# A change to a kernel

A Trainium2 kernel in raw Bass. Each change is traced through the code before it is run; then its result is given, and at the end why.

## The inputs

From the reference program:

~~~python
kernel_name = 'mk_gnn_ffn_d4_gnn_r32_854a38'
~~~

The reference program's inputs, by name, type and shape:

~~~text
x: float32 [3125, 256]
src: int32 [53125]
dst: int32 [53125]
edge_attr_2: float32 [53125, 2]
node_vec1: float32 [3125, 1]
L0_gnn_W1_l: float32 [256, 256]
L0_gnn_W1_r: float32 [256, 256]
L0_gnn_b1: float32 [256]
L0_gnn_W2_l: float32 [256, 256]
L0_gnn_W2_r: float32 [256, 256]
L0_gnn_b2: float32 [256]
L0_ffn_W_fx: float32 [256, 512]
L0_ffn_b_fx: float32 [512]
L0_ffn_W_x: float32 [256, 512]
L0_ffn_b_x: float32 [512]
L0_ffn_W_slice: float32 [64, 64]
L0_ffn_b_slice: float32 [64]
L0_ffn_W_q: float32 [64, 64]
L0_ffn_W_k: float32 [64, 64]
L0_ffn_W_v: float32 [64, 64]
L0_ffn_W_out: float32 [512, 256]
L0_ffn_b_out: float32 [256]
L0_ffn_temperature: float32 [1, 8, 1, 1]
L1_gnn_W1: float32 [256, 256]
L1_gnn_b1: float32 [256]
L1_gnn_W2: float32 [256, 256]
L1_gnn_b2: float32 [256]
L1_gnn_W3: float32 [256, 256]
L1_gnn_b3: float32 [256]
L1_ffn_gamma: float32 [256]
L1_ffn_beta: float32 [256]
L1_ffn_Wr: float32 [256, 8]
L1_ffn_br: float32 [8]
L1_ffn_W1: float32 [8, 256, 512]
L1_ffn_b1: float32 [8, 512]
L1_ffn_W2: float32 [8, 512, 256]
L1_ffn_b2: float32 [8, 256]
L2_gnn_W1: float32 [512, 256]
L2_gnn_b1: float32 [256]
L2_gnn_W2: float32 [1024, 256]
L2_gnn_b2: float32 [256]
L2_gnn_gamma: float32 [256]
L2_gnn_beta: float32 [256]
L2_ffn_Wr: float32 [256, 8]
L2_ffn_br: float32 [8]
L2_ffn_W1: float32 [8, 256, 512]
L2_ffn_b1: float32 [8, 512]
L2_ffn_W2: float32 [8, 512, 256]
L2_ffn_b2: float32 [8, 256]
L2_ffn_gamma: float32 [256]
L2_ffn_beta: float32 [256]
L3_gnn_w1_l: float32 [256, 256]
L3_gnn_w1_r: float32 [256, 256]
L3_gnn_b1: float32 [256]
L3_gnn_w2_l: float32 [256, 256]
L3_gnn_w2_r: float32 [256, 256]
L3_gnn_b2: float32 [256]
L3_ffn_Wr: float32 [256, 8]
L3_ffn_br: float32 [8]
L3_ffn_W1: float32 [8, 256, 256]
L3_ffn_b1: float32 [8, 256]
L3_ffn_g1: float32 [8, 256]
L3_ffn_be1: float32 [8, 256]
L3_ffn_m1: float32 [8, 256]
L3_ffn_v1: float32 [8, 256]
L3_ffn_W2: float32 [8, 256, 256]
L3_ffn_b2: float32 [8, 256]
L3_ffn_g2: float32 [8, 256]
L3_ffn_be2: float32 [8, 256]
L3_ffn_m2: float32 [8, 256]
L3_ffn_v2: float32 [8, 256]
L3_ffn_Wo: float32 [8, 256, 256]
L3_ffn_bo: float32 [8, 256]
~~~

## The kernel

This version passes the check below. Parts that the changes do not touch are left out, as marked.

~~~python
from contextlib import ExitStack, contextmanager
from math import ceil
import numpy as np
import concourse.bass as bass
from concourse import mybir
F32 = mybir.dt.float32
F32R = mybir.dt.float32r
F16 = mybir.dt.float16
BF16 = mybir.dt.bfloat16
I32 = mybir.dt.int32
U32 = mybir.dt.uint32
ALU = mybir.AluOpType
# ... lines 13 to 17 left out
D = 256
P = 128
KD = D // P
# ... lines 21 to 23 left out
CH = 392
NCH = 8
NP = CH * NCH
HALF = NP // 2
PARTS = 2
WIN = 16
KEYS = NT * WIN
AW = NP + WIN // 2
BIG = 4 * AW + 16384
DT = 112
NDT = HALF // DT
# ... lines 35 to 37 left out
EU = 16
SLOTS = 8
AHEAD = 4
PAD_DST = 1 << 20
NE = 8
H1 = 512
HEADS = 8
G = 64
# ... lines 46 to 62 left out
class Machine:
    def __init__(self, nc, stack, ins, out):
# ... lines 65 to 69 left out
        self.degree = sb("degree", [P, AW])
# ... lines 71 to 82 left out
        self.mean_of = sb("mean_of", [P, P])
        self.count = sb("count", [P, P])
        self.zeros = sb("zeros", [P, AW // 8], BF16)
        self.pick = sb("pick", [NE, NE, P])
        self.vecs = sb("vecs", [P, NVEC])
        self.eps = sb("eps", [P, 2])
        self.small = sb("small", [P, 320])
# ... lines 90 to 95 stand in the diff
    def place_activations(self):
        self.yT = self.sb("activations", [P, KD, NP])
        self.xT = self.sb("residual", [P, KD, NP])
    @contextmanager
    def room(self, words=BIG, split=0):
        with ExitStack() as stack:
# ... lines 102 to 105 left out
            else:
                self.gathered = stack.enter_context(self.nc.sbuf_tensor(f"gathered{self.rooms}", [P, SLOTS, D], F32))
# ... lines 108 to 110 left out
    def vec(self, name, i=None):
        at, n = VECS[name]
        return self.vecs[:, at:at + n] if i is None else self.vecs[:, at + i:at + i + 1]
    def part(self, at, *shape):
        n = int(np.prod(shape))
        v = self.big[:, at:at + n]
        if len(shape) == 2:
            v = v.rearrange("p (a b) -> p a b", a=shape[0])
        if len(shape) == 3:
            v = v.rearrange("p (a b c) -> p a b c", a=shape[0], b=shape[1])
        return v
# ... lines 122 to 124 left out
    REG = 4 * AW
@contextmanager
def phase(m, *names):
# ... lines 128 to 130 left out
        block = stack.enter_context(m.nc.Block())
# ... lines 132 to 134 left out
                def _(eng):
                    eng.nop()
        @block.sync
        def _(sp):
            for s in stale:
                sp.sem_clear(s)
# ... lines 141 to 145 left out
        before, m.stale = m.stale, []
# ... lines 147 to 152 left out
class Steps:
    def __init__(self, eng, sem):
        self.eng, self.sem, self.n = eng, sem, 0
    def __call__(self, ins):
        ins.then_inc(self.sem, 1)
        self.n += 1
        self.eng.wait_ge(self.sem, self.n)
def tile_at(i, u, width, per):
    return ds(i * (width * per) + u * width, width)
def setup(m, lo, key):
# ... lines 163 to 173 left out
    with phase(m, "loaded", "pool_step", "dst_ready", "base_ready", "dve_step") as \
            (block, loaded, pool_step, dst_ready, base_ready, dve_step):
        @block.sync
        def _(sp):
            sp.dma_start(dst, ins["dst"]).then_inc(loaded, 16)
            sp.dma_start(m.src[:, :], ins["src"]).then_inc(loaded, 16)
            sp.dma_start(m.edge_w[:, 0:EG], ins["edge_w"]).then_inc(loaded, 16)
            sp.dma_start(m.vecs[:, :], ins["vecs"]).then_inc(loaded, 16)
            sp.wait_ge(loaded, 64)
# ... lines 183 to 205 left out
        def _(act):
            act.wait_ge(loaded, 64)
            act.wait_ge(pool_step, 1)
            nc.scalar.activation(m.edge_abs[:, :], m.edge_w[:, :], ACT.Abs)
        @block.vector
        def _(dve):
            step = Steps(dve, dve_step)
            dve.wait_ge(loaded, 64)
# ... lines 214 to 237 left out
def build_counts(m, counts, lo, key, hot):
# ... lines 239 to 247 left out
        def _(pool):
            nc.gpsimd.memset(counts[:, NT // 2:, :], 0.0).then_inc(cleared, 1)
        @block.scalar
        def _(act):
            with act.Fori(0, EG // EU) as i:
                for h in range(2):
                    act.wait_ge(key_made, i * EU + h * SLOTS + 1)
                    nc.scalar.copy(m.base_cols[:, h, :], m.base[:, ds(i * EU + h * SLOTS, SLOTS)])
                    nc.scalar.copy(key_cols[:, h, :], key[:, ds(i * EU + (h + 1) * SLOTS, SLOTS)]).then_inc(staged, 1)
# ... lines 257 to 304 left out
    degree = m.degree[:, 0:NP]
    with phase(m, "stored", "ones_ready", "multiplied", "taken", "spans_ready", "dve_step") as \
            (block, stored, ones_ready, multiplied, taken, spans_ready, dve_step):
        @block.sync
        def _(sp):
            for h in range(2):
                for t in range(0, NT, 5):
                    sp.dma_start(m.counts[h, t:t + 5].rearrange("t p n -> p t n"),
                                 counts[0:TP, t:t + 5, h * HALF:(h + 1) * HALF]).then_inc(stored, 16)
            sp.wait_ge(stored, 16 * 10)
        @block.tensor
        def _(pe):
            pe.wait_ge(ones_ready, 1)
            for c in range(NCH):
                for t in range(NT):
                    last = nc.tensor.matmul(m.banks[c][:, 0:CH], ones, counts[:, t, c * CH:(c + 1) * CH],
                                            start=t == 0, stop=t == NT - 1)
                last.then_inc(multiplied, 1)
        @block.gpsimd
        def _(pool):
            nc.gpsimd.memset(ones, 1.0).then_inc(ones_ready, 1)
            pool.wait_ge(taken, 1)
            nc.gpsimd.partition_all_reduce(m.spans[:, 1:2], m.spans[:, 0:1], P, RMAX).then_inc(spans_ready, 1)
        @block.vector
        def _(dve):
# ... lines 330 to 334 left out
            nc.vector.tensor_reduce(m.spans[:, 2:3], degree, AX, ALU.max).then_inc(taken, 1)
# ... lines 336 to 345 left out
def general_sums(m, weighted=False):
    nc, ins = m.nc, m.ins
    nw = 3 if weighted else 1
    W = nw * DT
# ... lines 350 to 355 left out
    block_sums, acc, rows = reg(W), reg(3 * W).rearrange("p (f n) -> p f n", f=3), reg(D)
    if not weighted:
        hi, lo, back = reg(W // 2).bitcast(BF16), reg(W // 2).bitcast(BF16), reg(W)
    with phase(m, "loaded", "dve_step") as (block, loaded, dve_step):
        @block.sync
        def _(sp):
            sp.dma_start(raw.bitcast(I32), ins["dst"]).then_inc(loaded, 16)
        @block.vector
        def _(dve):
            nc.vector.tensor_copy(src_f, m.src[:, :])
            dve.wait_ge(loaded, 16)
            nc.vector.tensor_copy(rel, raw.bitcast(I32))
    with nc.Fori(0, 2) as h, nc.Fori(0, NDT) as j:
        with phase(m) as (block,):
            @block.vector
            def _(dve):
                nc.vector.tensor_copy(src_rel, src_f)
                nc.vector.memset(acc, 0.0)
        with nc.Fori(0, NT) as t:
            with phase(m, "made", "multiplied", "dve_step", "acc_ready", "block_ready", "rows_loaded", "stored") as \
                    (block, made, multiplied, dve_step, acc_ready, block_ready, rows_loaded, stored):
                @block.sync
                def _(sp):
                    if weighted:
                        sp.dma_start(rows[0:TP, :], m.table[ds(t * TP, TP), :]).then_inc(rows_loaded, 16)
                    else:
                        sp.wait_ge(block_ready, 2)
                        for of, to in ((hi, m.counts), (lo, m.counts_rest)):
                            sp.dma_start(to[ds(h, 1), ds(t, 1), :, ds(j * DT, DT)].rearrange("a b p n -> p (a b n)"),
                                         of[0:TP, :]).then_inc(stored, 16)
                        sp.wait_ge(stored, 32)
# ... lines 387 to 445 left out
def load_rows(m, rows, to):
    nc = m.nc
    stage = m.part(0, TU, D)
    with phase(m, "row_free", "transposed", *[f"row_loaded{u}" for u in range(TU)], "evacuated") as \
            (block, row_free, transposed, *row_loaded, evacuated):
        @block.sync
        def _(sp):
            with sp.Fori(0, NT // TU) as i:
                for u in range(TU):
                    sp.wait_ge(transposed, i * TU + u + 1)
                    sp.dma_start(stage[0:TP, u, :], rows[ds(i * (TU * TP) + u * TP, TP), :])\
                        .then_inc(row_loaded[u], 16)
        @block.gpsimd
        def _(pool):
            nc.gpsimd.memset(to[:, :, N:NP], 0.0)
        @block.tensor
        def _(pe):
            pe.sem_inc(transposed, TU)
            with pe.Fori(0, NT // TU) as i:
                for u in range(TU):
                    pe.wait_ge(row_loaded[u], i * 16 + 16)
# ... lines 467 to 472 left out
        def _(dve):
            dve.sem_inc(evacuated, TU)
            with dve.Fori(0, NT // TU) as i:
                for u in range(TU):
                    dve.wait_ge(transposed, i * TU + u + 1 + TU)
                    nc.vector.tensor_copy(to[:, :, tile_at(i, u, TP, TU)],
                                          m.banks[u][:, 0:KD * TP].rearrange("p (k n) -> p k n", k=KD))\
                        .then_inc(evacuated, 1)
def store_rows(m, of, rows):
    nc = m.nc
    cols = m.part(0, TU, KD, TP)
    tile = m.part(TU * KD * TP, TU, D)
    with phase(m, "staged", "transposed", *[f"row_stored{u}" for u in range(TU)], "evacuated") as \
            (block, staged, transposed, *row_stored, evacuated):
        @block.scalar
        def _(act):
            with act.Fori(0, NT // TU) as i:
                for u in range(TU):
                    act.wait_ge(transposed, i * TU + u + 1)
                    nc.scalar.copy(cols[:, u, :, :], of[:, :, tile_at(i, u, TP, TU)]).then_inc(staged, 1)
# ... lines 493 to 504 left out
        def _(dve):
            dve.sem_inc(evacuated, TU)
            with dve.Fori(0, NT // TU) as i:
                for u in range(TU):
                    dve.wait_ge(transposed, i * TU + u + 1 + TU)
                    dve.wait_ge(row_stored[u], i * 16 + 16)
                    nc.vector.tensor_copy(tile[0:TP, u, :], m.banks[u][0:TP, 0:D]).then_inc(evacuated, 1)
        @block.sync
        def _(sp):
            for u in range(TU):
                sp.sem_inc(row_stored[u], 16)
            with sp.Fori(0, NT // TU) as i:
                for u in range(TU):
                    sp.wait_ge(evacuated, i * TU + u + 1 + TU)
                    sp.dma_start(rows[ds(i * (TU * TP) + u * TP, TP), :], tile[0:TP, u, :])\
# ... lines 520 to 549 stand in the diff
            with act.Fori(0, NCH // LU) as i:
                for u in range(LU):
                    act.wait_ge(centred, i * LU + u + 1 + LU)
                    act.wait_ge(var_ready, i * LU + u + 1)
                    nc.scalar.activation(squares[:, u, :, :], to[:, :, tile_at(i, u, CH, LU)], ACT.Square)\
                        .then_inc(squared, 1)
                for u in range(LU):
                    act.wait_ge(var_ready, i * LU + u + 1 + LU)
                    act.wait_ge(normed, i * LU + u + 1)
                    nc.scalar.activation(root[:, u, :], m.banks[LU + u][:, 0:CH], ACT.Sqrt, bias=m.eps[:, 0:1])\
                        .then_inc(root_ready, 1)
        @block.vector
        def _(dve):
            dve.sem_inc(centred, LU)
# ... lines 564 to 570 stand in the diff
                                                       ALU.subtract)
                    last.then_inc(centred, 1)
                for u in range(LU):
                    cols = tile_at(i, u, CH, LU)
                    dve.wait_ge(root_ready, i * LU + u + 1 + LU)
                    nc.vector.reciprocal(root[:, u, :], root[:, u, :]).then_inc(dve_step, 1)
                    dve.wait_ge(dve_step, i * LU + u + 1)
                    dve.wait_ge(squared, i * LU + u + 1)
                    for k in range(KD):
                        last = nc.vector.tensor_tensor(to[:, k, cols], to[:, k, cols], root[:, u, :], ALU.mult)
                    last.then_inc(normed, 1)
                    if gamma:
                        dve.wait_ge(normed, i * LU + u + 1 + LU)
                        for k in range(KD):
                            last = nc.vector.tensor_scalar(to[:, k, cols], to[:, k, cols], m.vec(gamma, k),
                                                           m.vec(beta, k), ALU.mult, ALU.add)
                        last.then_inc(scaled, 1)
                    if add_to is not None:
                        dve.wait_ge(scaled, i * LU + u + 1)
                        for k in range(KD):
                            nc.vector.tensor_tensor(add_to[:, k, cols], add_to[:, k, cols], to[:, k, cols], ALU.add)
def turn_rows(m, of):
    nc = m.nc
    cols = m.part(0, TU, KD, TP)
    rows = row_tiles(m)
    with phase(m, "staged", "transposed", "evacuated") as (block, staged, transposed, evacuated):
        @block.scalar
        def _(act):
            with act.Fori(0, NT // TU) as i:
                for u in range(TU):
                    act.wait_ge(transposed, i * TU + u + 1)
                    nc.scalar.copy(cols[:, u, :, :], of[:, :, tile_at(i, u, TP, TU)]).then_inc(staged, 1)
# ... lines 603 to 614 left out
        def _(dve):
            dve.sem_inc(evacuated, TU)
            with dve.Fori(0, NT // TU) as i:
                for u in range(TU):
                    dve.wait_ge(transposed, i * TU + u + 1 + TU)
                    nc.vector.tensor_copy(one_tile(rows, i, u), m.banks[u][0:TP, 0:D]).then_inc(evacuated, 1)
# ... lines 621 to 626 left out
def count_product(m, counts, first, with_self=False):
    nc = m.nc
    sums = m.sums
    rows = row_tiles(m)
# ... lines 631 to 635 left out
    with phase(m, *[f"counts_loaded{u}" for u in range(TU)], "high_ready", "act_ready", "dve_ready", "consumed",
# ... lines 637 to 639 left out
        def _(sp):
            for h in range(2):
                with sp.Fori(0, NT // TU) as i:
                    for u in range(TU):
                        sp.wait_ge(act_ready, h * NT + i * TU + u + 1)
                        sp.wait_ge(dve_ready, h * NT + i * TU + u + 1)
                        sp.dma_start(stream[0:TP, u, :], counts[h][ds(i * TU + u, 1)].rearrange("a p n -> p (a n)"))\
                            .then_inc(counts_loaded[u], 16)
# ... lines 648 to 683 left out
        def _(act):
            act.sem_inc(act_ready, TU)
            for h in range(2):
                with act.Fori(0, NT // TU) as i:
                    for u in range(TU):
                        act.wait_ge(consumed, h * NT + i * TU + u + 1)
                        nc.scalar.copy(parts[0:TP, u, 0, :], one_tile(rows, i, u)).then_inc(high_ready, 1)
# ... lines 691 to 716 left out
def weighted_sums(m):
# ... lines 718 to 720 left out
    W = 3 * WIN
    edge_cols = m.small[:, 0:2 * 3 * SLOTS].rearrange("p (h j n) -> p h j n", h=2, j=3)
    fetched = m.fetched
    rows = [m.gathered[:, k, :] if k < SLOTS else m.part(8 * AW, EU - SLOTS, D)[:, k - SLOTS, :] for k in range(EU)]
    product = lambda k: m.banks[k // AHEAD][:, k % AHEAD * 8 * WIN:(k % AHEAD + 1) * 8 * WIN]
    DONE = EU // AHEAD + 1
    with phase(m, "staged", "made", "multiplied", "added", "cleared", "slot_claimed", "edges_staged", "half_claimed") as \
            (block, staged, made, multiplied, added, cleared, slot_claimed, edges_staged, half_claimed):
        @block.scalar
        def _(act):
            nc.scalar.copy(m.part(4 * AW, 32, AW // 8), repeat_first(m.zeros[:, :], 32)).then_inc(cleared, 1)
            with act.Fori(0, EG // EU) as i:
                for h in range(2):
                    act.wait_ge(made, i * EU + h * SLOTS + 1)
                    nc.scalar.copy(m.base_cols[:, h, :], m.base[:, ds(i * EU + h * SLOTS, SLOTS)])
                    for j, of in enumerate((m.dst_rel, m.edge_abs, m.edge_w)):
                        last = nc.scalar.copy(edge_cols[:, h, j, :], of[:, ds(i * EU + (h + 1) * SLOTS, SLOTS)])
                    last.then_inc(edges_staged, 1)
# ... lines 739 to 755 left out
        def _(pe):
            pe.sem_inc(multiplied, DONE)
            with pe.Fori(0, EG // EU) as i:
                for k in range(EU):
# ... lines 760 to 764 left out
                    for f in range(KD):
                        to = product(k)[:, 0:KD * W].rearrange("p (w f n) -> p f w n", w=3, f=KD)[:, f, :, :]
                        last = nc.tensor.matmul(to, rows[k][:, f * P:(f + 1) * P], hot[:, s, :, :],
                                                start=True, stop=True)
                    if k % AHEAD == AHEAD - 1:
                        to = m.banks[k // AHEAD][:, :].rearrange("p (k n) -> p k n", k=AHEAD)[:, :, KD * W:]
# ... lines 771 to 773 left out
        def _(dve):
# ... lines 775 to 780 left out
            for k in range(SLOTS):
                make(k, *(of[:, k:k + 1] for of in (m.dst_rel, m.edge_abs, m.edge_w)))
# ... lines 783 to 793 left out
                        dve.wait_ge(multiplied, i * (EU // AHEAD) + k // AHEAD + 1 + DONE)
                    dve.wait_ge(added, i * EU + k + SLOTS)
                    view = all_sums[:, :, ds(at, WIN)]
                    nc.vector.tensor_tensor(view, view, product(k).rearrange(
                        "p (w n) -> p w n", w=8), ALU.add).then_inc(added, 1)
                    make(s, *(edge_cols[:, half, j, s:s + 1] for j in range(3)))
# ... lines 800 to 810 stand in the diff
                sp.dma_start(w[:, j, :, :], ins[name].rearrange("(k p) o -> p k o", p=P)).then_inc(loaded, 16)
        @block.tensor
        def _(pe):
            pe.sem_inc(multiplied, 2)
            pe.wait_ge(loaded, 32)
            with pe.Fori(0, NCH // 2) as i:
                for u in range(2):
                    pe.wait_ge(averaged, i * 2 + u + 1 + 2)
                    pe.wait_ge(taken, i * 2 + u + 1)
                    mu = mean[:, u, :].rearrange("p (k n) -> p k n", k=KD)
                    for f in range(KD):
                        cols = slice(f * P, (f + 1) * P)
                        for k in range(KD):
                            nc.tensor.matmul(m.banks[2 * u + f][:, 0:CH], w[:, 1, k, cols],
                                             m.yT[:, k, tile_at(i, u, CH, 2)], start=k == 0, stop=False)
                        for k in range(KD):
                            last = nc.tensor.matmul(m.banks[2 * u + f][:, 0:CH], w[:, 0, k, cols],
                                                    mu[:, k, :], start=False, stop=k == KD - 1)
# ... lines 829 to 837 stand in the diff
                cols = tile_at(i, u, CH, 2)
                for k in range(KD):
                    last = nc.vector.tensor_tensor(mu[:, k, :], sums[:, k, cols], inverse[:, cols], ALU.mult)
                last.then_inc(averaged, 1)
            with dve.Fori(0, NCH // 2) as i:
                for u in range(2):
                    dve.wait_ge(multiplied, i * 2 + u + 1)
                    average(i, u)
                if last_layer:
                    for u in range(2):
                        cols = tile_at(i, u, CH, 2)
                        dve.wait_ge(multiplied, i * 2 + u + 1 + 2)
                        for f in range(KD):
                            last = nc.vector.scalar_tensor_tensor(
                                m.xT[:, f, cols], m.banks[2 * u + f][:, 0:CH], m.vec(b, f), m.xT[:, f, cols],
# ... lines 853 to 874 left out
def slice_attention(m):
# ... lines 876 to 886 left out
    pair = reg(4, P)
# ... lines 888 to 912 left out
    with phase(m, "cleared", "loaded", "multiplied", "dve_step") as (block, cleared, loaded, multiplied, dve_step):
        @block.gpsimd
        def _(pool):
            nc.gpsimd.memset(attn, 0.0)
            nc.gpsimd.memset(tok, 0.0)
            nc.gpsimd.memset(wT[:, :, N:NP], 0.0)
            nc.gpsimd.memset(pair, 0.0).then_inc(cleared, 1)
        @block.sync
        def _(sp):
            def load(to, of):
                sp.dma_start(to, of).then_inc(loaded, 16)
# ... lines 924 to 933 left out
            sp.wait_ge(loaded, 16 * 14)
        @block.tensor
        def _(pe):
            pe.wait_ge(loaded, 16 * 14)
            for j in range(HP):
                for k in range(KD):
                    nc.tensor.matmul(m.banks[k][:, j * P:(j + 1) * P], wx_t[:, j, k * P:(k + 1) * P], pair[:, 0, :],
                                     start=True, stop=True)
                last = nc.tensor.matmul(m.banks[2][0:1, j * P:(j + 1) * P], m.vec("L0_ffn_b_x", j), pair[:, 0, :],
                                        start=True, stop=True)
            last.then_inc(multiplied, 1)
        @block.vector
        def _(dve):
            step = Steps(dve, dve_step)
            dve.wait_ge(loaded, 16 * 14)
# ... lines 949 to 958 left out
    LOGITS, ROWS, TURNED, NORM, MIXED = (0, 1), 2, (3, 4), 5, (6, 7)
    with phase(m, "staged", "y_turned", "y_taken", "logits_ready", "centred", "exped", "normed", "mixed_in",
# ... lines 961 to 964 left out
        def _(act):
            act.sem_inc(y_taken, 1)
            act.sem_inc(w_taken, 2)
            def front(i, u):
                act.wait_ge(mixed_in, i * TU + u + 1)
                nc.scalar.copy(y_cols[:, u, :, :], m.yT[:, :, tile_at(i, u, TP, TU)]).then_inc(staged, 1)
                act.wait_ge(y_turned, i * TU + u + 1)
                nc.scalar.copy(y_rows[0:TP, u, :], m.banks[ROWS][0:TP, 0:D]).then_inc(y_taken, 1)
            def back(i, u):
                act.wait_ge(centred, i * TU + u + 1 + 1)
# ... lines 975 to 990 left out
        def _(pe):
# ... lines 992 to 995 left out
            def front(i, u):
# ... lines 997 to 1001 left out
                pe.wait_ge(centred, i * TU + max(u - 1, 0) + 1)
# ... lines 1003 to 1007 left out
            def back(i, u):
                pe.wait_ge(normed, i * TU + u + 1)
# ... lines 1010 to 1033 left out
        def _(dve):
            heads = lambda ap: ap.rearrange("p (h g) -> p h g", h=HEADS)
            def centre(i, u):
# ... lines 1037 to 1041 left out
                nc.vector.tensor_tensor(heads(probs[0:TP, u, :]), logits, repeat_last(top[0:TP, u, :], G),
                                        ALU.subtract).then_inc(centred, 1)
            def norm(i, u):
# ... lines 1045 to 1048 left out
                nc.vector.reciprocal(tot[0:TP, u, :], tot[0:TP, u, :]).then_inc(inverted, 1)
                dve.wait_ge(inverted, i * TU + u + 1)
                nc.vector.tensor_tensor(p, p, repeat_last(tot[0:TP, u, :], G), ALU.mult).then_inc(normed, 1)
            dve.sem_inc(centred, 1)
# ... lines 1053 to 1058 left out
    with phase(m, "multiplied", "taken", "dve_step", "exped") as (block, multiplied, taken, dve_step, exped):
# ... lines 1060 to 1102 left out
        def _(act):
            act.wait_ge(exped, 1)
            nc.scalar.activation(score, score, ACT.Exp).then_inc(exped, 1)
        @block.vector
        def _(dve):
# ... lines 1108 to 1138 left out
            for b in range(2):
                rows = slice(b * G, (b + 1) * G)
# ... lines 1141 to 1151 left out
    with phase(m, "multiplied", "taken") as (block, multiplied, taken):
        @block.tensor
        def _(pe):
            with pe.Fori(0, NCH // 2) as i:
                for u in range(2):
                    pe.wait_ge(taken, i * 2 + u + 1)
                    for f in range(KD):
                        for j in range(HP):
                            last = nc.tensor.matmul(m.banks[2 * u + f][:, 0:CH], mo[:, j, f * P:(f + 1) * P],
                                                    wT[:, j, tile_at(i, u, CH, 2)], start=j == 0, stop=j == HP - 1)
                    last.then_inc(multiplied, 1)
        @block.vector
        def _(dve):
            dve.sem_inc(taken, 2)
            with dve.Fori(0, NCH // 2) as i:
                for u in range(2):
                    cols = tile_at(i, u, CH, 2)
                    dve.wait_ge(multiplied, i * 2 + u + 1)
                    for f in range(KD):
                        last = nc.vector.scalar_tensor_tensor(m.xT[:, f, cols], m.banks[2 * u + f][:, 0:CH],
                                                              m.vec("L0_ffn_b_out", f), m.xT[:, f, cols],
                                                              ALU.add, ALU.add)
                    last.then_inc(taken, 1)
# ... lines 1175 to 1195 stand in the diff
        with phase(m, "loaded", "multiplied", "taken", "scaled_back", "gelu_done") as \
                (block, loaded, multiplied, taken, scaled_back, gelu_done):
            @block.sync
            def _(sp):
                sp.dma_start(w, ins[f"L1_gnn_W{layer}"].rearrange("(k p) o -> p k o", p=P)).then_inc(loaded, 16)
            @block.tensor
            def _(pe):
                pe.wait_ge(loaded, 16)
                with pe.Fori(0, NCH // 2) as i:
                    for u in range(2):
                        pe.wait_ge(taken, i * 2 + u + 1)
                        for f in range(KD):
                            for k in range(KD):
                                last = nc.tensor.matmul(m.banks[2 * u + f][:, 0:CH], w[:, k, f * P:(f + 1) * P],
                                                        m.sums[:, k, tile_at(i, u, CH, 2)], start=k == 0,
# ... lines 1211 to 1213 left out
            def _(dve):
                dve.sem_inc(taken, 2)
                with dve.Fori(0, NCH // 2) as i:
# ... lines 1217 to 1247 left out
def gates(m, w_r, b_r, top_two):
# ... lines 1249 to 1253 left out
    def rows(*shape):
# ... lines 1255 to 1262 left out
    with phase(m, "loaded", "ordered", "multiplied", "logits_taken") as (block, loaded, ordered, multiplied, logits_taken):
        @block.sync
        def _(sp):
            sp.dma_start(wr, ins[w_r].rearrange("(k p) e -> p k e", p=P)).then_inc(loaded, 16)
            sp.dma_start(br, ins[b_r]).then_inc(loaded, 16)
        @block.gpsimd
        def _(pool):
            order_i = rows(NE).bitcast(I32)
            nc.gpsimd.memset(gate[:, N:NP], 0.0)
            nc.gpsimd.iota(order_i, [[-1, NE]], base=NE, channel_multiplier=0).then_inc(ordered, 1)
            pool.wait_ge(ordered, 1)
            nc.gpsimd.tensor_copy(order, order_i)
        @block.tensor
        def _(pe):
            pe.wait_ge(loaded, 32)
            with pe.Fori(0, NCH // 2) as i:
                for u in range(2):
                    pe.wait_ge(logits_taken, i * 2 + u + 1)
                    for k in range(KD):
                        last = nc.tensor.matmul(m.banks[u][0:NE, 0:CH], wr[:, k, :], m.yT[:, k, tile_at(i, u, CH, 2)],
                                                start=k == 0, stop=k == KD - 1)
                    last.then_inc(multiplied, 1)
        @block.vector
        def _(dve):
            dve.wait_ge(loaded, 32)
            dve.sem_inc(logits_taken, 2)
            with dve.Fori(0, NCH // 2) as i:
                for u in range(2):
                    dve.wait_ge(multiplied, i * 2 + u + 1)
                    nc.vector.tensor_scalar(logit[:, tile_at(i, u, CH, 2)], m.banks[u][0:NE, 0:CH], br, None,
                                            ALU.add).then_inc(logits_taken, 1)
    def turn(of, to, back):
        with phase(m, "staged", "transposed", "taken", "bank_claimed") as (block, staged, transposed, taken, bank_claimed):
            @block.scalar
            def _(act):
                with act.Fori(0, NT // TU) as i:
                    for u in range(TU):
                        act.wait_ge(transposed, i * TU + u + 1)
                        if back:
                            nc.scalar.copy(stage[0:TP, u, 0:NE], of[:, ds(i * TU + u, 1), :]
                                           .rearrange("p a e -> p (a e)")).then_inc(staged, 1)
                        else:
                            nc.scalar.copy(stage[0:NE, u, :], of[:, tile_at(i, u, TP, TU)]).then_inc(staged, 1)
# ... lines 1306 to 1319 left out
            def _(dve):
                dve.sem_inc(taken, TU)
                with dve.Fori(0, NT // TU) as i:
                    for u in range(TU):
                        dve.wait_ge(transposed, i * TU + u + 1 + TU)
                        if back:
                            nc.vector.tensor_copy(to[:, tile_at(i, u, TP, TU)], m.banks[u][0:NE, 0:TP]).then_inc(taken, 1)
# ... lines 1327 to 1330 left out
    with phase(m, "dve_step", "centred", "exped") as (block, dve_step, centred, exped):
        @block.scalar
        def _(act):
            act.wait_ge(centred, 1)
            v = b if top_two else W
            nc.scalar.activation(v, v, ACT.Exp).then_inc(exped, 1)
        @block.vector
        def _(dve):
# ... lines 1339 to 1346 left out
            if top_two:
# ... lines 1348 to 1350 left out
                nc.vector.tensor_tensor(b, b, a, ALU.subtract).then_inc(centred, 1)
# ... lines 1352 to 1358 left out
            else:
                step(nc.vector.tensor_reduce(a, L, AX, ALU.max))
                tt(W, L, wide(a), ALU.subtract).then_inc(centred, 1)
# ... lines 1362 to 1366 left out
    with phase(m, "stored") as (block, stored):
        @block.sync
        def _(sp):
            sp.dma_start(m.gate_rows, gate).then_inc(stored, 16)
            sp.wait_ge(stored, 16)
# ... lines 1372 to 1378 left out
def experts(m, layers, activate, per_feature, out_bias):
# ... lines 1380 to 1404 left out
    banks, first_bank = [], 0
# ... lines 1406 to 1410 left out
    def steps():
        for step in range(ITEMS + L - 1):
# ... lines 1413 to 1418 left out
    with phase(m, *names, "y_high", "y_low", "scalars_staged", "out_taken", "weighed_ready", "raw_loaded", "raw_used", "raw_high", "weights_ready",
# ... lines 1420 to 1424 left out
        def _(sp):
            def load_weights(e):
                to = 0
# ... lines 1428 to 1431 left out
            def turn(i, last):
                for u in range(2):
                    for c in range(NCH):
                        sp.wait_ge(out_taken, i * ITEMS + u * NCH + c + 1)
                        sp.dma_start(gate[:, c % 2, :], m.gate_rows[ds(i * 2 + u, 1), c * CH:(c + 1) * CH]
                                     .rearrange("e n -> (e n)").partition_broadcast(P)).then_inc(gate_loaded[c % 2], 16)
# ... lines 1438 to 1446 left out
        def _(pool):
            with pool.Fori(0, NE // 2) as i:
                for u in range(2):
                    pool.wait_ge(raw_loaded, (i * 2 + u + 1) * (16 * L))
                    pool.wait_ge(ready[-1], i * ITEMS + u * NCH + NCH)
# ... lines 1452 to 1489 left out
        def _(act):
            for s in range(L - 1):
                act.sem_inc(activated[s], layers[s].H)
            for k in range(KD):
                nc.scalar.copy(y[:, 0, k, :], m.yT[:, k, :]).then_inc(y_high, 1)
            act.wait_ge(y_low, KD)
            with act.Fori(0, NE // 2) as i:
                for s, l in enumerate(layers[:-1]):
                    act.wait_ge(activated[s], i * (ITEMS * l.H) + l.H)
                    for to, of in zip(scalars[s], per_feature[s]):
                        nc.scalar.copy(to, of[:, ds(i * (2 * l.H), 2 * l.H)]).then_inc(scalars_staged, 1)
# ... lines 1501 to 1515 left out
        def _(dve):
# ... lines 1517 to 1523 left out
            with dve.Fori(0, NE // 2) as i:
                for s, n in steps():
# ... lines 1526 to 1533 left out
                    dve.wait_ge(gate_loaded[c % 2], (i * NCH + n // 2 + 1) * 16)
# ... lines 1535 to 1541 left out
                    nc.vector.tensor_tensor(m.xT[:, :, cols], m.xT[:, :, cols], weighed, ALU.add).then_inc(out_taken, 1)
# ... lines 1543 to 1546 left out
        return m.nc.scalar.activation(to, of, ACT.Gelu, bias=scalars[0])
    experts(m, TOP_TWO, gelu, [[m.vec("L1_ffn_b1")]], "L1_ffn_b2")
def directional(m):
# ... lines 1550 to 1563 left out
    with phase(m, "loaded", "snorm_loaded0", "snorm_loaded1", "edge_products", "own_taken", "joined", "absolute", "multiplied", "out_taken",
# ... lines 1565 to 1568 left out
        def _(sp):
            sp.dma_start(w1, ins["L2_gnn_W1"].rearrange("(k p) o -> p k o", p=P)).then_inc(loaded, 16)
            sp.dma_start(w2, ins["L2_gnn_W2"].rearrange("(k p) o -> p k o", p=P)).then_inc(loaded, 16)
            with sp.Fori(0, NCH // 2) as i:
                for u in range(2):
                    sp.wait_ge(out_taken, i * 2 + u + 1)
                    sp.dma_start(snorm[:, u, :], ins["snorm"][ds(i * 2 * CH + u * CH, CH)].partition_broadcast(P))\
                        .then_inc((snorm_loaded0, snorm_loaded1)[u], 16)
        @block.tensor
        def _(pe):
            pe.wait_ge(loaded, 32)
# ... lines 1580 to 1616 left out
        def _(dve):
# ... lines 1618 to 1620 left out
            with dve.Fori(0, NCH // 2) as i:
                for u in range(2):
# ... lines 1623 to 1625 left out
                    def step(ins_):
                        ins_.then_inc(dve_step, 1)
                        n[0] += 1
                        dve.wait_ge(dve_step, c * PER + n[0])
# ... lines 1630 to 1665 left out
    with phase(m, "centred", "squared", "rooted", "scaled_ready", "relu_done", "dve_step") as \
            (block, centred, squared, rooted, scaled_ready, relu_done, dve_step):
        @block.scalar
        def _(act):
            act.wait_ge(centred, 1)
            for f in range(KD):
                last = nc.scalar.activation(sq[:, f, 0:N], sums[:, f, 0:N], ACT.Square, accum_out=stat[:, 4 + f:5 + f])
            last.then_inc(squared, 1)
            act.wait_ge(scaled_ready, 1)
            nc.scalar.activation(stat[:, 4:6], stat[:, 4:6], ACT.Sqrt, bias=m.eps[:, 0:1]).then_inc(rooted, 1)
            act.wait_ge(scaled_ready, 2)
# ... lines 1677 to 1680 left out
        def _(dve):
# ... lines 1682 to 1688 left out
            last.then_inc(centred, 1)
            dve.wait_ge(squared, 1)
            nc.vector.tensor_scalar(stat[:, 4:6], stat[:, 4:6], 1.0 / N, None, ALU.mult).then_inc(scaled_ready, 1)
            dve.wait_ge(rooted, 1)
            step(nc.vector.reciprocal(stat[:, 4:6], stat[:, 4:6]))
            nc.vector.tensor_tensor(stat[:, 6:8], stat[:, 4:6], m.vec("L2_gnn_gamma"), ALU.mult).then_inc(scaled_ready, 1)
# ... lines 1695 to 1698 left out
def experts_for_all(m):
# ... lines 1700 to 1710 left out
    row = lambda j: m.small[0:1, 16 + NE * j:16 + NE * (j + 1)]
# ... lines 1712 to 1716 left out
    with phase(m, "loaded", "ordered", "averaged", "multiplied", "centred", "exped", "dve_step", "chosen_ready",
# ... lines 1718 to 1721 left out
        def _(sp):
            sp.dma_start(wr, ins["L2_ffn_Wr"].rearrange("(k p) e -> p k e", p=P)).then_inc(loaded, 16)
            sp.dma_start(br, ins["L2_ffn_br"]).then_inc(loaded, 16)
# ... lines 1725 to 1734 left out
        def _(pool):
            nc.gpsimd.iota(order_i, [[-1, NE]], base=NE, channel_multiplier=0).then_inc(ordered, 1)
            pool.wait_ge(ordered, 1)
            nc.gpsimd.tensor_copy(order, order_i).then_inc(ordered, 1)
        @block.tensor
        def _(pe):
            pe.wait_ge(loaded, 32)
            pe.wait_ge(averaged, 1)
# ... lines 1743 to 1750 left out
        def _(act):
            for n, v in enumerate((weight, weight, one(3))):
                act.wait_ge(centred, n + 1)
                nc.scalar.activation(v, v, ACT.Exp).then_inc(exped, 1)
        @block.vector
        def _(dve):
# ... lines 1757 to 1760 left out
            nc.vector.tensor_scalar(mean, mean, 1.0 / N, None, ALU.mult).then_inc(averaged, 1)
            dve.wait_ge(multiplied, 1)
            step(nc.vector.tensor_tensor(logit, m.banks[0][0:1, 0:NE], br, ALU.add))
            def softmax(of, n):
                step(nc.vector.tensor_reduce(one(0), of, AX, ALU.max))
                nc.vector.tensor_scalar(weight, of, one(0), None, ALU.subtract).then_inc(centred, 1)
# ... lines 1767 to 1787 left out
            nc.vector.tensor_tensor(one(3), one(5), one(4), ALU.subtract).then_inc(centred, 1)
# ... lines 1789 to 1830 left out
        def _(act):
            act.sem_inc(gelu_done, HT)
            with act.Fori(0, NCH) as c:
                for e in range(2):
                    for h in range(HT):
                        act.wait_ge(hidden_ready, (c * 2 + e) * HT + h + 1)
                        act.wait_ge(consumed, (c * 2 + e) * HT + h + 1)
                        nc.scalar.activation(hidden[:, e, h, :], m.banks[h][:, 0:CH], ACT.Gelu,
                                             bias=b1[:, e, h:h + 1]).then_inc(gelu_done, 1)
# ... lines 1840 to 1851 left out
def experts_deep(m):
# ... lines 1853 to 1855 left out
    with phase(m, "rooted", "dve_step") as (block, rooted, dve_step):
        @block.scalar
        def _(act):
            for l, n in enumerate("12"):
                last = nc.scalar.activation(scale[:, l, :], m.vec("L3_ffn_v" + n), ACT.Sqrt, bias=m.eps[:, 1:2])
            last.then_inc(rooted, 1)
        @block.vector
        def _(dve):
            step = Steps(dve, dve_step)
            dve.wait_ge(rooted, 1)
            step(nc.vector.reciprocal(scale, scale))
            for l, n in enumerate("12"):
# ... lines 1868 to 1871 left out
            for l, n in enumerate("12"):
                nc.vector.tensor_tensor(bias[:, l, :], bias[:, l, :], m.vec("L3_ffn_be" + n), ALU.add)
    def norm_relu(to, of, scalars):
        return m.nc.scalar.activation(to, of, ACT.Relu, bias=scalars[0], scale=scalars[1])
    experts(m, DEEP, norm_relu, [[bias[:, s, :], scale[:, s, :]] for s in range(2)], "L3_ffn_bo")
def program(nc, ins, out, stop=8):
    with ExitStack() as stack:
        m = Machine(nc, stack, ins, out)
        with nc.sbuf_tensor("source_tiles", [P, 2, EG + 2 * AHEAD], F32) as tiles:
            lo, key = tiles[:, 0, :], tiles[:, 1, :]
            with m.room(10 * EG + KEYS):
                setup(m, lo, key)
            with nc.sbuf_tensor("counts_in_sbuf", [P, NT, AW], BF16) as counts, \
                    nc.sbuf_tensor("edge_one_hots", [P, 2 * AHEAD * (P + KEYS)], BF16) as hot:
                build_counts(m, counts, lo, key, hot)
# ... lines 1887 to 1892 stand in the diff
        summing, other = dict(words=SUM_ROOM, split=SUM_SPLIT), {}
        sublayers = [
            [(summing, lambda: sage(m, "L0_gnn_W1_l", "L0_gnn_W1_r", "L0_gnn_b1", "L0_gnn_W2_l", "L0_gnn_W2_r",
                                    "L0_gnn_b2"))],
            [(other, lambda: slice_attention(m))],
            [(summing, lambda: gcn(m))],
            [(other, lambda: (layer_norm(m, m.yT, m.yT, "L1_ffn_gamma", "L1_ffn_beta"),
                              gates(m, "L1_ffn_Wr", "L1_ffn_br", top_two=True))),
             (experts_room(TOP_TWO), lambda: experts_top_two(m))],
            [(other, lambda: directional(m))],
            [(other, lambda: experts_for_all(m))],
            [(summing, lambda: sage(m, "L3_gnn_w1_l", "L3_gnn_w1_r", "L3_gnn_b1", "L3_gnn_w2_l", "L3_gnn_w2_r",
                                    "L3_gnn_b2"))],
# ... lines 1906 to 1916 stand in the diff
def kernel(**inputs):
    import concourse.bacc as bacc
    from concourse.bass_utils import run_bass_kernel_spmd as run
    a = {k: np.asarray(v) for k, v in inputs.items()}
    def by_group(v, pad):
        full = np.full(P * EG, pad, v.dtype)
        full[:E] = v
        return np.ascontiguousarray(full.reshape(EG, P).T)
    ins = {
# ... lines 1926 to 1929 left out
        "snorm": np.pad(a["node_vec1"][:, 0], (0, NP - N)),
# ... lines 1931 to 1956 left out
~~~

## The check

Each version is built for the chip and then run in the instruction-level simulator with its race detector on. The run must end, and the outputs must be finite and agree with the reference within bounds. A version can fail by a data race, a semaphore race, a deadlock, NaN or inf, wrong values, a read of memory that it has not written, or a refusal by the build. The simulator fills memory that was never written with NaN and refuses most reads of bytes that still belong to an earlier tile.

## Change 1, to the kernel above

~~~diff
--- before.py
+++ after.py
@@ -90,6 +90,7 @@
         self.banks = [stack.enter_context(nc.psum_tensor(f"bank{i}", [P, 512], F32)) for i in range(8)]
         self.fetched = [stack.enter_context(nc.semaphore(f"fetched{s}")) for s in range(EU)]
         self.table = nc.dram_tensor("table", [N, D], F32, kind="Internal").ap()
+        self.inverses = nc.dram_tensor("inverses", [2, NP], F32, kind="Internal").ap()
         self.gate_rows = nc.dram_tensor("gate_rows", [NE, NP], F32, kind="Internal").ap()
         self.counts = nc.dram_tensor("counts", [2, NT, TP, HALF], BF16, kind="Internal").ap()
         self.counts_rest = nc.dram_tensor("counts_rest", [2, NT, TP, HALF], BF16, kind="Internal").ap()
@@ -520,30 +521,83 @@
                         .then_inc(row_stored[u], 16)
             for u in range(TU):
                 sp.wait_ge(row_stored[u], 16 * (NT // TU) + 16)
-def layer_norm(m, of, to, gamma=None, beta=None, add_to=None):
+INVERSE, INVERSE_ROOT = 0, 1
+def degree_row(m):
+    return m.part(2 * AW, NP)
+def invert_degrees(m):
+    nc = m.nc
+    ROWS = NDT * 4
+    small = m.small[0:ROWS, 0:3 * (NP // ROWS)].rearrange("p (j n) -> p j n", j=3)
+    of, inverse, root = small[:, 0, :], small[:, 1, :], small[:, 2, :]
+    with phase(m, "degrees_out", "loaded", "dve_step", "rooted", "computed", "stored") as \
+            (block, degrees_out, loaded, dve_step, rooted, computed, stored):
+        @block.sync
+        def _(sp):
+            sp.dma_start(m.inverses[0:1, :], m.degree[0:1, 0:NP]).then_inc(degrees_out, 16)
+            sp.wait_ge(degrees_out, 16)
+            sp.dma_start(of, m.inverses[0].rearrange("(p n) -> p n", p=ROWS)).then_inc(loaded, 16)
+            sp.wait_ge(computed, 1)
+            for j, v in ((INVERSE, inverse), (INVERSE_ROOT, root)):
+                sp.dma_start(m.inverses[j].rearrange("(p n) -> p n", p=ROWS), v).then_inc(stored, 16)
+            sp.wait_ge(stored, 32)
+        @block.scalar
+        def _(act):
+            act.wait_ge(dve_step, 1)
+            nc.scalar.activation(root, root, ACT.Sqrt).then_inc(rooted, 1)
+        @block.vector
+        def _(dve):
+            step = Steps(dve, dve_step)
+            dve.wait_ge(loaded, 16)
+            step(nc.vector.tensor_scalar(root, of, 1.0, None, ALU.add))
+            step(nc.vector.tensor_scalar(inverse, of, 1.0, None, ALU.max))
+            step(nc.vector.reciprocal(inverse, inverse))
+            dve.wait_ge(rooted, 1)
+            nc.vector.reciprocal(root, root).then_inc(computed, 1)
+def layer_norm(m, of, to, gamma=None, beta=None, add_to=None, row=None):
     nc = m.nc
     LU = 4
     squares = m.part(0, LU, KD, CH)
     root = m.part(LU * KD * CH, LU, CH)
-    with phase(m, "mean_ready", "centred", "squared", "var_ready", "root_ready", "normed", "scaled", "dve_step") as \
-            (block, mean_ready, centred, squared, var_ready, root_ready, normed, scaled, dve_step):
+    pair = m.part(LU * (KD + 1) * CH, LU, CH)
+    assert LU * (KD + 2) * CH <= 2 * AW
+    with phase(m, "mean_ready", "centred", "squared", "var_ready", "root_ready", "normed", "scaled", "dve_step",
+               "row_loaded", "paired", "squares_paired", "pool_claimed") as \
+            (block, mean_ready, centred, squared, var_ready, root_ready, normed, scaled, dve_step,
+             row_loaded, paired, squares_paired, pool_claimed):
+        @block.sync
+        def _(sp):
+            if row is not None:
+                sp.dma_start(degree_row(m), m.inverses[row].partition_broadcast(P)).then_inc(row_loaded, 16)
+                sp.wait_ge(row_loaded, 16)
+        @block.gpsimd
+        def _(pool):
+            with pool.Fori(0, NCH // LU) as i:
+                for u in range(LU):
+                    cols = tile_at(i, u, CH, LU)
+                    pool.wait_ge(mean_ready, i * LU + u + 1)
+                    pool.sem_inc(pool_claimed, 1)
+                    nc.gpsimd.tensor_tensor(pair[:, u, :], of[:, 0, cols], of[:, 1, cols], ALU.add)\
+                        .then_inc(paired, 1)
+                for u in range(LU):
+                    pool.wait_ge(squared, i * LU + u + 1)
+                    pool.sem_inc(pool_claimed, 1)
+                    nc.gpsimd.tensor_tensor(squares[:, u, 0, :], squares[:, u, 0, :], squares[:, u, 1, :], ALU.add)\
+                        .then_inc(squares_paired, 1)
         @block.tensor
         def _(pe):
             pe.sem_inc(var_ready, LU)
+            pe.sem_inc(mean_ready, LU)
             with pe.Fori(0, NCH // LU) as i:
                 for u in range(LU):
                     pe.wait_ge(centred, i * LU + u + 1)
-                    for k in range(KD):
-                        last = nc.tensor.matmul(m.banks[u][:, 0:CH], m.mean_of[:, :],
-                                                of[:, k, tile_at(i, u, CH, LU)], start=k == 0, stop=k == KD - 1)
-                    last.then_inc(mean_ready, 1)
+                    pe.wait_ge(paired, i * LU + u + 1)
+                    nc.tensor.matmul(m.banks[u][:, 0:CH], m.mean_of[:, :], pair[:, u, :], start=True, stop=True)\
+                        .then_inc(mean_ready, 1)
                 for u in range(LU):
-                    pe.wait_ge(squared, i * LU + u + 1)
+                    pe.wait_ge(squares_paired, i * LU + u + 1)
                     pe.wait_ge(root_ready, i * LU + u + 1)
-                    for k in range(KD):
-                        last = nc.tensor.matmul(m.banks[LU + u][:, 0:CH], m.mean_of[:, :],
-                                                squares[:, u, k, :], start=k == 0, stop=k == KD - 1)
-                    last.then_inc(var_ready, 1)
+                    nc.tensor.matmul(m.banks[LU + u][:, 0:CH], m.mean_of[:, :], squares[:, u, 0, :], start=True,
+                                     stop=True).then_inc(var_ready, 1)
         @block.scalar
         def _(act):
             act.sem_inc(root_ready, LU)
@@ -564,7 +618,7 @@
             dve.sem_inc(normed, LU)
             with dve.Fori(0, NCH // LU) as i:
                 for u in range(LU):
-                    dve.wait_ge(mean_ready, i * LU + u + 1)
+                    dve.wait_ge(mean_ready, i * LU + u + 1 + LU)
                     for k in range(KD):
                         cols = tile_at(i, u, CH, LU)
                         last = nc.vector.tensor_tensor(to[:, k, cols], of[:, k, cols], m.banks[u][:, 0:CH],
@@ -800,11 +854,11 @@
 def sage_update(m, w_l, w_r, b, last_layer):
     nc, ins = m.nc, m.ins
     w = m.part(m.REG, 2, KD, D)
-    inverse = m.part(m.REG + 1024, NP)
+    inverse = degree_row(m)
     mean = m.part(m.REG + 1024 + NP, 2, KD * CH)
     sums = m.sums
-    with phase(m, "loaded", "dve_step", "averaged", "multiplied", "taken") as \
-            (block, loaded, dve_step, averaged, multiplied, taken):
+    with phase(m, "loaded", "averaged", "multiplied", "taken") as \
+            (block, loaded, averaged, multiplied, taken):
         @block.sync
         def _(sp):
             for j, name in enumerate((w_l, w_r)):
@@ -829,9 +883,6 @@
                     last.then_inc(multiplied, 1)
         @block.vector
         def _(dve):
-            step = Steps(dve, dve_step)
-            step(nc.vector.tensor_scalar(inverse, m.degree[:, 0:NP], 1.0, None, ALU.max))
-            step(nc.vector.reciprocal(inverse, inverse))
             dve.sem_inc(averaged, 2)
             def average(i, u):
                 mu = mean[:, u, :].rearrange("p (k n) -> p k n", k=KD)
@@ -1175,21 +1226,13 @@
 def gcn(m):
     nc, ins = m.nc, m.ins
     w = m.part(m.REG, KD, D)
-    inv_root = m.part(2 * AW, NP)
+    inv_root = degree_row(m)
     scaled = m.part(m.REG + 512, 2, KD, CH)
-    with phase(m, "loops_added", "rooted", "scaled_ready") as (block, loops_added, rooted, scaled_ready):
-        @block.vector
-        def _(dve):
-            nc.vector.tensor_scalar(inv_root, m.degree[:, 0:NP], 1.0, None, ALU.add).then_inc(loops_added, 1)
-            dve.wait_ge(rooted, 1)
-            nc.vector.reciprocal(inv_root, inv_root).then_inc(scaled_ready, 1)
-            dve.wait_ge(scaled_ready, 1)
+    with phase(m) as (block,):
+        @block.vector
+        def _(dve):
             for k in range(KD):
                 nc.vector.tensor_tensor(m.yT[:, k, :], m.yT[:, k, :], inv_root, ALU.mult)
-        @block.scalar
-        def _(act):
-            act.wait_ge(loops_added, 1)
-            nc.scalar.activation(inv_root, inv_root, ACT.Sqrt).then_inc(rooted, 1)
     for layer in (1, 2, 3):
         neighbour_sums(m, with_self=True)
         b = f"L1_gnn_b{layer}"
@@ -1887,6 +1930,7 @@
         with m.room():
             with if_general(m):
                 general_sums(m)
+            invert_degrees(m)
         m.place_activations()
         with m.room():
             load_rows(m, ins["x"], m.xT)
@@ -1906,11 +1950,12 @@
             [(other, lambda: gates(m, "L3_ffn_Wr", "L3_ffn_br", top_two=False)),
              (experts_room(DEEP), lambda: experts_deep(m))],
         ]
-        for steps in sublayers[:stop]:
+        rows = {0: INVERSE, 2: INVERSE_ROOT, 6: INVERSE}
+        for number, steps in enumerate(sublayers[:stop]):
             for j, (room, step) in enumerate(steps):
                 with m.room(**room):
                     if j == 0:
-                        layer_norm(m, m.xT, m.yT)
+                        layer_norm(m, m.xT, m.yT, row=rows.get(number))
                     step()
         with m.room():
             store_rows(m, m.xT, out)
~~~

### Trace

1. The hunks in order.
   - Machine: new DRAM tensor `inverses` [2, NP], F32.
   - `degree_row` names `m.part(2 * AW, NP)`. `invert_degrees` is a new phase over `m.small`, `m.degree`, `m.inverses` and six semaphores.
   - `layer_norm` gains `pair`, a `row` DMA on sync, a gpsimd loop, four semaphores, single matmuls into banks u and LU+u, and an initial 4 on `mean_ready`. The DVE wait on `mean_ready` rises by LU.
   - `sage_update`: `inverse` moves from `m.REG + 1024` to `degree_row`; the two computing steps and `dve_step` go.
   - `gcn`: `inv_root` keeps its address; its computation and the scalar block go.
   - `program` calls `invert_degrees` after the `if_general` block and passes `row=rows.get(number)` for sublayers 0, 2 and 6.

2. Shapes of `invert_degrees`. NP = 392·8 = 3136, HALF = 1568, NDT = 14 and ROWS = 56, so NP // ROWS = 56 and 56·56 = 3136 covers each row exactly. `m.small[0:56, 0:168]` lies within 320 columns. The views start at partition 0, are F32, and serve VectorE and ScalarE from SBUF; all are legal operands.

3. Order inside that phase. Can the reload of row 0 read DRAM before it lands? `sp.wait_ge(degrees_out, 16)` stands between the DMAs, and the Trainium skill asks for exactly such a completion wait on a dependent DMA. DVE waits `loaded` 16, writes `root` = degree+1 (`dve_step` 1), then `inverse` = max(degree,1) (2), then its reciprocal (3). Steps waits after each, which covers same-engine read-after-write. ACT waits `dve_step` 1 and takes Sqrt in place on `root`, disjoint from `inverse`. DVE waits `rooted` 1, takes the reciprocal and increments `computed`. Sync then overwrites row 0, whose reader finished before `loaded` reached 16. `stored` counts 32 over two DMAs, waited only at the full total.

4. Is one partition of `degree` enough? The old code inverted each partition separately. The printed degree matmul uses `ones` as stationary operand, so all output partitions carry the same column sum; copying lines 330 to 334 are not shown. The printed `tensor_reduce(..., degree, ...)` reads all NP columns, and the old code read the full `m.degree[:, 0:NP]`, so partition 0 has every column. Both inverses see the same values and formulas as before. The call is outside `if_general`, so it runs on either branch.

5. `layer_norm` scratch. `squares` takes 4·2·392 = 3136 words, `root` 3136..4704, and `pair` 4704..6272. 2·AW = 2·3144 = 6288, so the assertion holds. `degree_row` occupies 6288..9424, disjoint from all three, and a later inner `layer_norm` with `row=None` also cannot touch it.

6. Mean path, first trip. PE raises `mean_ready` to 4; DVE raises `centred` to 4. Pool at i=0, u=0 needs `mean_ready` 1, adds the two halves, and `paired` becomes 1. PE needs `centred` 1 and `paired` 1, writes bank 0, and `mean_ready` becomes 5. DVE now waits 0+0+1+4 = 5, which is this matmul and not the initial credit. At u=3 DVE waits 8. At i=1, u=0 Pool waits 5, so `pair[:, 0]` is rewritten only after its matmul read it; PE waits `centred` 5, after the subtraction emptied bank 0. Last trip i=1, u=3: Pool waits 8, PE waits `centred` 8 and `paired` 8, DVE waits 12. The counts agree.

7. In-place calls use `of` = `to` = yT. Could DVE overwrite columns Pool still reads? DVE's write follows `mean_ready`, which follows the matmul, which follows `paired` on Pool's completion. The chain orders it, and other trips use different columns.

8. Variance path. Pool waits `squared` i·4+u+1, adds the second half into `squares[:, u, 0, :]`, and increments `squares_paired`. PE waits that and `root_ready`, and its matmul increments `var_ready`. ACT refills squares at i=1 only at `var_ready` 5+u, after the matmul, hence after Pool finished. The sqrt waits `var_ready` i·4+u+5, the current matmul. DVE normalises only after `squared` i·4+u+1, so it does not overwrite `to` under ACT's read.

9. Deadlock over Pool's program order? Pool does four pairs, then four square sums. Square sums at i=0 need ACT squares, which need `centred` 5..8, which need only the first four pairs. Pairs at i=1 need `mean_ready` 5..8, already given. No cycle forms.

10. Pool legality and cores. Both Pool adds use F32 SBUF operands and no PSUM. Inputs come from other engines behind semaphores, or the same partitions, so the warning that consecutive Pool instructions are not a barrier between cores is not met. Sharing ports with DVE only blocks. `pool_claimed` is incremented by one engine and no printed wait reads it, so no wait on it can race or get stuck. Each matmul is `start=True, stop=True`, so stale bits of PSUM do not matter. Summing before multiplying by `mean_of` changes rounding only.

11. Row DMA. `m.inverses[row].partition_broadcast(P)` repeats a source, which is allowed, and sync waits 16 before its block ends. With `row=None` sync and the destination stay untouched. Sublayers 0 and 6 (sage) get row 0, sublayer 2 (gcn) row 1; all three are in `summing` rooms, where gcn already placed data at this address.

12. Does the row survive until use? In `gcn` the scaling of yT comes at once. In `sage`, the neighbour sums run between the load and `sage_update`, and again before the second update. `row_tiles`, `m.sums` and `stream` addresses are left out. The old gcn held `inv_root` at this same address with `neighbour_sums` called inside its layer loop, and `scaled_back` suggests use after it, though lines 1217 to 1247 are not shown. Printed writers at `m.part` offsets, `cols` and `tile` at the start and `w` and `mean` from 4·AW, miss 6288..9424; nothing printed collides.

13. Removed waits. `loops_added`, `rooted` and `scaled_ready` leave gcn together with every printed user; `dve_step` leaves `sage_update` with its Steps. `averaged` still starts at 2, and PE still waits i·2+u+1+2. The `inverse` read in `average` now relies on a DMA waited in an earlier phase.

14. Forecast: no printed line yields a failure. The riskiest new access is the `degree_row` read in `sage_update`, with `sp.wait_ge(row_loaded, 16)` closing its write and the bound `LU * (KD + 2) * CH <= 2 * AW` keeping layer-norm scratch away. The remaining doubt is an unseen writer in the left-out sums code. A pass is expected.

Verdict before the run: it passes the check (chance of passing: 84 in 100).

### Result

The version passed the check.

## Why change 1 passed

A near version read memory that it had not written, or went out of bounds:

~~~text
RuntimeError: Attempt to read data for sbuf tensor big4 (id: 37) accessed memory that's potentially conflicting with
  - counts_in_sbuf (line 1927, 
~~~

From that version to this one:

~~~diff
--- before.py
+++ after.py
@@ -562,7 +562,7 @@
     assert LU * (KD + 2) * CH <= 2 * AW
     with phase(m, "mean_ready", "centred", "squared", "var_ready", "root_ready", "normed", "scaled", "dve_step",
-               "row_loaded", "paired", "squares_paired") as \
+               "row_loaded", "paired", "squares_paired", "pool_claimed") as \
             (block, mean_ready, centred, squared, var_ready, root_ready, normed, scaled, dve_step,
-             row_loaded, paired, squares_paired):
+             row_loaded, paired, squares_paired, pool_claimed):
         @block.sync
         def _(sp):
@@ -576,10 +576,10 @@
                     cols = tile_at(i, u, CH, LU)
                     pool.wait_ge(mean_ready, i * LU + u + 1)
-                    pool.sem_inc(paired, 1)
+                    pool.sem_inc(pool_claimed, 1)
                     nc.gpsimd.tensor_tensor(pair[:, u, :], of[:, 0, cols], of[:, 1, cols], ALU.add)\
                         .then_inc(paired, 1)
                 for u in range(LU):
                     pool.wait_ge(squared, i * LU + u + 1)
-                    pool.sem_inc(squares_paired, 1)
+                    pool.sem_inc(pool_claimed, 1)
                     nc.gpsimd.tensor_tensor(squares[:, u, 0, :], squares[:, u, 0, :], squares[:, u, 1, :], ALU.add)\
                         .then_inc(squares_paired, 1)
@@ -591,9 +591,9 @@
                 for u in range(LU):
                     pe.wait_ge(centred, i * LU + u + 1)
-                    pe.wait_ge(paired, 2 * (i * LU + u + 1))
+                    pe.wait_ge(paired, i * LU + u + 1)
                     nc.tensor.matmul(m.banks[u][:, 0:CH], m.mean_of[:, :], pair[:, u, :], start=True, stop=True)\
                         .then_inc(mean_ready, 1)
                 for u in range(LU):
-                    pe.wait_ge(squares_paired, 2 * (i * LU + u + 1))
+                    pe.wait_ge(squares_paired, i * LU + u + 1)
                     pe.wait_ge(root_ready, i * LU + u + 1)
                     nc.tensor.matmul(m.banks[LU + u][:, 0:CH], m.mean_of[:, :], squares[:, u, 0, :], start=True,
~~~

The weak place is Pool's hand-over of `pair` to PE. Now `paired` rises only through `.then_inc(paired, 1)` on the add, so `pe.wait_ge(paired, i * LU + u + 1)` passes only once that tile's add has finished. `pool.sem_inc(pool_claimed, 1)` feeds a semaphore that no printed wait reads.

In the near version `pool.sem_inc(paired, 1)` raised the same semaphore, and PE waited for `2 * (i * LU + u + 1)`. The rule, from the Trainium skill's PSUM page, is that a semaphore instruction runs on the sequencer, which waits only for earlier instructions to be dispatched. `mean_ready` starts at 4, so Pool's first four waits pass at once. The four stand-alone increments could bring `paired` to 4 before any add completed, while PE needs 2 for tile 0 and 4 for tile 1. The matmul then reads a `pair` slot not yet written, whose bytes still belong to `counts_in_sbuf`.

The message names `big4` and `counts_in_sbuf`, not the slot; `pair[:, 0, :]` is likely. `squares_paired` was mixed in the same way, but its slots already hold ACT's squares, so an early read there would take an unsummed half (not run).

The row read is ordered separately by `sp.wait_ge(row_loaded, 16)`.

On a chip. No chip run of this version is shown, and a pass in the simulator leaves that open.

The trace in hindsight. The forecast was right. Step 6 decided it: `paired` becomes 1 only from the add, PE waits for 1, and the last trip waits for 8. Step 7 rests on the same completion increment, and step 8 does this for `squares_paired`.

The trace did not ask whether a stand-alone increment can run before the add finishes; step 10 only notes that no printed wait reads `pool_claimed`. Step 14 ranked the `degree_row` read as riskiest, which the near version's fault does not touch.

Steps 4 and 12 rested partly on left-out lines: the copying into `m.degree`, and the addresses of `row_tiles`, `m.sums` and `stream`. The pass settles both for this input in the simulator.

To carry over. When a new producer on Pool hands tiles to PE, check that the awaited count can be reached only once the producing instruction has completed; a later tile's stand-alone `sem_inc` on that semaphore can stand in for an earlier tile's completion increment and let the reader start early.
